# A change to a kernel

A Trainium2 kernel in raw Bass. Each change is traced through the code before it is run; then its result is given, and at the end why.

## The inputs

From the reference program:

~~~python
kernel_name = 'mk_decoder_postln_d1_seqx_r8_8b29e0'
~~~

The reference program's inputs, by name, type and shape:

~~~text
x: float32 [4, 256, 256]
itok_BxS_13_99985: int32 [4, 256]
ctx_2048: float32 [4, 256, 256]
L0_attn_Wq: float32 [256, 256]
L0_attn_bq: float32 [256]
L0_attn_Wk: float32 [256, 64]
L0_attn_bk: float32 [64]
L0_attn_Wv: float32 [256, 64]
L0_attn_bv: float32 [64]
L0_attn_Wo: float32 [256, 256]
L0_attn_bo: float32 [256]
L0_ffn_W_up: float32 [256, 256]
L0_ffn_W_down: float32 [256, 256]
L0_ffn_W_gate: float32 [8, 256]
L0_ffn_W_expert: float32 [256, 256]
~~~

## The kernel

This version passes the check below. Parts that the changes do not touch are left out, as marked.

~~~python
from contextlib import ExitStack
import numpy as np
import concourse.bass as bass
from concourse import mybir
F32 = mybir.dt.float32
F32R = mybir.dt.float32r
BF16 = mybir.dt.bfloat16
I32 = mybir.dt.int32
ALU = mybir.AluOpType
ACT = mybir.ActivationFunctionType
AX = mybir.AxisListType
P = 128
B, S, D = 4, 256, 256
NT = S // P
ND = D // P
H, G = 16, 4
R = H // G
HD = D // H
KVW = G * HD
E = 4
VOCAB = 12500
TPE = VOCAB // E
NG = 8
EPS = 1e-5
MASK = -4.0e9
SCALE = float(HD) ** -0.5
QPARTS = (0, 0, 0, 1, 1, 2)
KPARTS = (0, 1, 2, 0, 1, 0)
NPART = len(QPARTS)
KQ = NPART * HD
HB = P // HD
NQB = H // HB
UNITS = 3
VW = 2 * HD
def steps():
    yield "xsplit", 0, 0
    for b in (0, 1):
        yield from (("project", b, 0), ("project", b, 1), ("split", b, 0), ("project", b, 2),
                    ("split", b, 1), ("low", b, 0), ("xsplit", b + 1, 0), ("split", b, 2), ("low", b, 1),
                    ("project", b, 3), ("low", b, 2))
    yield from (("max", 0, u) for u in range(UNITS * G))
    yield "maxrow", 0, 0
    for b in range(B + 2):
        o, p, m, n = b - 2, b - 1, b + 1, b + 2
        between = (
            (("heads", p, 0), ("project", n, 0), ("heads", p, 1)),
            (("x2t", o, 0), ("project", n, 1), ("split", n, 0), ("x2t", o, 1)),
            (("attnt", p, 0), ("attnt", p, 1), ("low", n, 0), ("split", n, 1), ("up", o, 0)),
            (("wo", p, 0), ("wo", p, 1), ("low", n, 1)),
            (("gate", o, 0), ("norm1", p, 0), ("norm1", p, 1), ("gate", o, 1)),
            (("x1t", p, 0), ("mix", o, 0), ("x1t", p, 1), ("mix", o, 1), ("project", n, 2)),
            (("expert", p, 0), ("ffn", o, 0)),
            (("expert", p, 1), ("ffn", o, 1), ("split", n, 2)),
            (("down", p, 0), ("norm3", o, 0), ("expert", p, 2)),
# ... lines 55 to 65 left out
SHARED = 3
SHARED_USES = {"project": 1, "maxrow": 1, "pv": 1, "heads": 1, "attnt": 1, "wo": 1, "x1t": 1, "expert": 1, "x2t": 1,
               "up": 1, "gate": 1, "ffn": 1}
def shared_use():
    n, first = 0, {}
    for s in steps():
        first[s] = n
        n += SHARED_USES.get(s[0], 0)
    return first
def decoder_layer(nc, a):
    first_use = shared_use()
    with ExitStack() as ctx:
        def sb(name, shape, dt=F32):
            return ctx.enter_context(nc.sbuf_tensor(name, shape, dt))
        def bank(name, shape):
            return ctx.enter_context(nc.psum_tensor(name, shape, F32))
        def sem(name):
            return ctx.enter_context(nc.semaphore(name))
# ... lines 84 to 100 left out
        w_gx_hi, w_gx_lo = sb("w_gx_hi", [P, ND, D + NG], F32R), sb("w_gx_lo", [P, ND, D + NG], F32R)
        w_dn = sb("w_dn", [P, ND, D])
        half_power = sb("half_power", [P, NT])
        tok = sb("tok", [P, B * S], I32)
        route = sb("route", [P, E, B * S], BF16)
        x_bo = sb("x_bo", [P, B * NT, D])
        xt = sb("xt", [P, ND, 2, S])
        xt_hi, xt_lo = sb("xt_hi", [P, ND, 2, S], F32R), sb("xt_lo", [P, ND, 2, S], F32R)
        rc, rs = sb("rc", [P, 2, S]), sb("rs", [P, 2, S])
        qk_rot, qk_rest = sb("qk_rot", [P, 3, S]), sb("qk_rest", [P, 3, S])
        qk_parts = sb("qk_parts", [P, 3, 3, S], BF16)
        q_st = sb("q_st", [KQ + 1, 2, H, S], BF16)
        k_st = sb("k_st", [KQ + 1, 3, G, S], BF16)
        v_st = sb("v_st", [P, 2, NT, G, VW])
# ... lines 115 to 125 left out
        x1, x2 = sb("x1", [P, NT, D]), sb("x2", [P, NT, D])
        x1t_hi, x1t_lo = sb("x1t_hi", [P, ND, S], F32R), sb("x1t_lo", [P, ND, S], F32R)
        x2t_hi, x2t_lo = sb("x2t_hi", [P, ND, S], F32R), sb("x2t_lo", [P, ND, S], F32R)
        th, sq = sb("th", [P, 2, ND, S]), sb("sq", [P, 2, ND, S])
        hid = sb("hid", [P, 2, ND, S])
        up_t = sb("up_t", [P, ND, S])
        top = sb("top", [P, NT, 8])
        gd, ge, gs, gr, gw, gt = (sb(n, [P, NT]) for n in ("gd", "ge", "gs", "gr", "gw", "gt"))
        moe, moe_x = sb("moe", [P, NT, D]), sb("moe_x", [P, NT, D])
# ... lines 135 to 141 left out
        names = ("w_qk_hi w_qk_lo xt_hi xt_lo w_ex_hi w_ex_lo w_ffn_hi w_ffn_lo consts pool_consts route_ge route_mid "
                 "route_done x_bo_done proj_mm v_mm rope_cos rope_sin rot_done hi_part rest_done mid_part parts_done "
                 "max_mm max_red mxt_mm score_mm exp_done masked_done pv_mm heads_mm "
                 "rden_done attn_mm wo_mm x1_done x1t_mm x1t_hi_done "
                 "gate_mm tanh_done sqr_done hid_done down_mm  x2_done x2t_mm x2t_hi_done up_mm "
                 "gx_mm top_done gdiff_done gexp_done gsum_done grec_done gw_done moe_x_done ffn_mm "
                 "y_done").split()
        s = {n: sem(n) for n in names}
        z_done, stats_done, mv_done, veps_done, rstd_done = (
            [sem(f"{n}{k}") for k in range(3)] for n in ("z_done", "stats_done", "mv_done", "veps_done", "rstd_done"))
        moved = [sem(f"moved{i}") for i in range(3)]
        mx_moved = [sem(f"mx_moved{i}") for i in range(2)]
        stored = [sem(f"stored{i}") for i in range(2)]
        shared_read = [sem(f"shared_read{i}") for i in range(SHARED)]
        MOVED = 16 * NPART
        def take_shared(pe, step, k=0):
            n = first_use[step] + k
            if n >= SHARED:
                pe.wait_ge(shared_read[n % SHARED], n // SHARED)
            return shared[n % SHARED]
        def shared_of(step, k=0):
            n = first_use[step] + k
            return shared[n % SHARED], shared_read[n % SHARED], n // SHARED + 1
        def wait_shared(eng, step, k=0):
            _, read, value = shared_of(step, k)
            eng.wait_ge(read, value)
        def three_pass(pe, out, w_hi, w_lo, m_hi, m_lo):
            n = len(w_hi)
            for k in range(n):
                pe.matmul(out, w_hi[k], m_hi[k], start=(k == 0), stop=False)
                pe.matmul(out, w_hi[k], m_lo[k], start=False, stop=False)
                last = pe.matmul(out, w_lo[k], m_hi[k], start=False, stop=(k == n - 1))
            return last
        block = ctx.enter_context(nc.Block())
        @block.sync
        def _(sp):
            def load(dst, src, signal):
                sp.dma_start(dst, src).then_inc(signal, 16)
            w_qk_view = a["w_qk"].rearrange("(k p) n -> p k n", p=P)
            load(w_qk[:, :, 0:P], w_qk_view[:, :, 0:P], ld["w_k"])
            xt_view = a["x_t"].rearrange("(k p) (b s) -> p k b s", p=P, b=B)
            load(xt[:, :, 0, :], xt_view[:, :, 0, :], ld_xt[0])
            load(w_qk[:, :, P:5 * P], w_qk_view[:, :, P:5 * P], ld["w_q"])
            load(cos[:, :], a["cos"], ld["tabs"])
            load(sin[:, :], a["sin"], ld["tabs"])
            load(rope_k[:, :], a["rope_k"], ld["tabs"])
            load(b_qk[:, :], a["b_qk"], ld["tabs"])
            load(w_v[:, :, :], a["w_v"].rearrange("(k p) n -> p k n", p=P), ld["w_v"])
            load(bv_all[:, :, :], a["b_v"].rearrange("(o t n) -> o t n", o=1, t=1).to_broadcast([P, NT, KVW]),
                 ld["w_v"])
            load(xt[:, :, 1, :], xt_view[:, :, 1, :], ld_xt[1])
            load(causal[:, :, :], a["causal"].rearrange("p (r k) -> p r k", r=R), ld["mask"])
            load(ident_bf[:, :], a["ident_bf"], ld["mask"])
            load(ident[:, :], a["ident"], ld["mask"])
            load(tok[:, :], a["tok"].rearrange("b s -> (b s)").rearrange("(o n) -> o n", o=1)
                 .to_broadcast([P, B * S]), ld["tok"])
            load(w_ex[:, :, :, :], a["w_ex"].rearrange("(k p) (e f) -> p k e f", p=P, e=E), ld["w_ex"])
            load(x_bo[:, :, :], a["x"].rearrange("(t p) d -> p t d", p=P), ld["x"])
            load(bo_all[:, :], a["b_o"].rearrange("(o n) -> o n", o=1).to_broadcast([P, D]), ld["x"])
            load(w_o[:, :, :], a["w_o"].rearrange("(k p) n -> p k n", p=P), ld["w_o"])
            load(w_up[:, :, :], a["w_up"].rearrange("(k p) n -> p k n", p=P), ld["w_ffn"])
            load(w_gx[:, :, :], a["w_gx"].rearrange("(k p) n -> p k n", p=P), ld["w_ffn"])
            load(w_dn[:, :, :], a["w_dn"].rearrange("(k p) n -> p k n", p=P), ld["w_ffn"])
            for step in steps():
                name, b, i = step
                c = b % 2
                if name == "project" and i == 3 and b + 2 < B:
                    sp.wait_ge(s["v_mm"], b + 1)
                    sp.wait_ge(s["xt_lo"], b + 1)
                    load(xt[:, :, c, :], xt_view[:, :, b + 2, :], ld_xt[b + 2])
                elif name == "low":
                    sp.wait_ge(s["parts_done"], 3 * b + i + 1)
                    read = (UNITS * G * (b - 2), UNITS * G * (b - 2) + UNITS * G // 2, UNITS * G * (b - 1))[i]
                    if b >= (3, 2, 2)[i]:
                        sp.wait_ge(s["score_mm"], read)
                    for n in range(NPART):
                        rows = slice(n * HD, (n + 1) * HD)
                        if i:
                            dst = q_st[rows, c, HB * (i - 1):HB * i, :]
                            src = qk_parts[:, i, QPARTS[n], :]
                        else:
                            dst = k_st[rows, b % 3, :, :]
                            src = qk_parts[0:KVW, i, KPARTS[n], :]
                        sp.dma_start(dst, src).then_inc(moved[i], 16)
                elif name == "maxrow":
                    wait_shared(sp, step)
                    sp.dma_start(q_st[KQ:KQ + 1, c, :, :], neg_mx[:, c, :]).then_inc(mx_moved[c], 16)
                elif name == "norm3":
                    sp.wait_ge(s["y_done"], NT * b + i + 1)
                    t = NT * b + i
                    sp.dma_start(a["out"][t * P:(t + 1) * P, :], y_out[:, c, i, :]).then_inc(stored[c], 16)
            sp.wait_ge(stored[0], 16 * NT * 2)
            sp.wait_ge(stored[1], 16 * NT * 2)
        @block.tensor
        def _(pe):
            for step in steps():
# ... lines 238 to 262 left out
                elif name == "max":
                    g, u = divmod(i, UNITS)
                    if i == 0:
                        pe.wait_ge(moved[0], MOVED * (b + 1))
                        pe.wait_ge(moved[1], MOVED * (b + 1))
                        pe.wait_ge(ld["mask"], 48)
                    if i == UNITS * G // 2:
                        pe.wait_ge(moved[2], MOVED * (b + 1))
                    n = UNITS * G * b + i
                    if n >= 2:
                        pe.wait_ge(s["max_red"], n - 1)
# ... lines 274 to 307 left out
                elif name == "pv":
                    ps = take_shared(pe, step)
                    wait_shared(pe, ("project", b, 3))
                    pe.wait_ge(s["exp_done"], UNITS * G * (b + 1))
                    pe.wait_ge(s["masked_done"], 2 * G * (b + 1))
# ... lines 313 to 348 left out
                elif name == "expert":
                    ps = take_shared(pe, step)
                    pe.wait_ge(s["w_ex_lo"], 1)
                    for t in range(NT):
                        wait_shared(pe, ("x1t", b, t))
                    for m in range(ND):
                        cols = slice(m * P, (m + 1) * P)
                        last = three_pass(pe, ps[:, m * S:(m + 1) * S],
# ... lines 357 to 359 left out
                                          [x1t_lo[:, k, :] for k in range(ND)])
                    last.then_inc(s["gate_mm"], 1)
                elif name == "down":
                    n = E * b + i
                    pe.wait_ge(s["hid_done"], n + 1)
                    if i == 0 and b:
                        pe.wait_ge(z_done[1], b)
                    for t in range(NT):
                        for k in range(ND):
                            last = pe.matmul(down_ps[:, t, :], hid[:, n % 2, k, t * P:(t + 1) * P],
                                             w_ex[:, k, i, :], start=(i == 0 and k == 0 and t == 0),
                                             stop=(i == E - 1 and k == ND - 1), skip_group_check=True)
                    last.then_inc(s["down_mm"], 1)
                elif name == "up":
                    ps = take_shared(pe, step)
                    pe.wait_ge(s["w_ffn_lo"], 2)
                    for t in range(NT):
                        wait_shared(pe, ("x2t", b, t))
                    for m in range(ND):
                        cols = slice(m * P, (m + 1) * P)
                        last = three_pass(pe, ps[:, m * S:(m + 1) * S],
# ... lines 381 to 383 left out
                                          [x2t_lo[:, k, :] for k in range(ND)])
                    last.then_inc(s["up_mm"], 1)
                elif name == "gate":
                    ps = take_shared(pe, step)
                    tt = slice(i * P, (i + 1) * P)
                    three_pass(pe, ps[:, 0:D + NG],
                               [x2t_hi[:, k, tt] for k in range(ND)], [x2t_lo[:, k, tt] for k in range(ND)],
                               [w_gx_hi[:, k, :] for k in range(ND)], [w_gx_lo[:, k, :] for k in range(ND)],
                               ).then_inc(s["gx_mm"], 1)
                elif name == "ffn":
                    ps = take_shared(pe, step)
                    wait_shared(pe, ("up", b, 0))
                    for k in range(ND):
                        last = pe.matmul(ps[:, 0:D], up_t[:, k, i * P:(i + 1) * P], w_dn[:, k, :],
# ... lines 398 to 400 left out
        def _(act):
            for n, cols in enumerate((slice(0, P), slice(P, 5 * P))):
                act.wait_ge(ld[("w_k", "w_q")[n]], 16)
                act.activation(w_qk_hi[:, :, cols], w_qk[:, :, cols], ACT.Copy).then_inc(s["w_qk_hi"], 1)
            def ffn_highs():
                act.wait_ge(ld["w_ffn"], 48)
                for w, hi in ((w_up, w_up_hi), (w_gx, w_gx_hi)):
                    act.activation(hi[:, :, :], w[:, :, :], ACT.Copy).then_inc(s["w_ffn_hi"], 1)
            def expert_highs():
                act.wait_ge(ld["w_ex"], 16)
                act.activation(w_ex_hi[:, :, :, :], w_ex[:, :, :, :], ACT.Copy).then_inc(s["w_ex_hi"], 1)
            for step in steps():
                name, b, i = step
# ... lines 414 to 420 left out
                       .then_inc(s["exp_done"], 1)
                elif name == "project" and i < 3:
                    act.wait_ge(s["rot_done"], 3 * b + i + 1)
                    if b:
                        act.wait_ge(moved[i], MOVED * b)
                    rows = slice(0, P if i else KVW)
                    act.activation(qk_parts[rows, i, 0, :], qk_rot[rows, i, :], ACT.Copy)\
                       .then_inc(s["hi_part"], 1)
                elif name == "split":
                    rows = slice(0, P if i else KVW)
                    act.wait_ge(s["rest_done"], 3 * b + i + 1)
                    act.activation(qk_parts[rows, i, 1, :], qk_rest[rows, i, :], ACT.Copy)\
                       .then_inc(s["mid_part"], 1)
                elif name == "maxrow":
                    ps, read, _ = shared_of(step)
                    act.wait_ge(s["mxt_mm"], b + 1)
                    if b >= 2:
                        act.wait_ge(mx_moved[c], 16 * (b // 2))
                    act.activation(neg_mx[:, c, :], ps[0:H, 0:S], ACT.Copy, scale=-1.0).then_inc(read, 1)
                    if b == 0:
                        expert_highs()
                        ffn_highs()
                elif name == "pv":
                    n = NT * b + i
                    ps, read, _ = shared_of(step)
                    act.wait_ge(s["pv_mm"], n + 1)
                    if b:
                        act.wait_ge(s["heads_mm"], n - NT + 1)
                    act.activation(heads_t[:, i, :], ps[:, :], ACT.Copy).then_inc(read, 1)
                elif name == "attnt":
                    n = NT * b + i
# ... lines 452 to 455 left out
                    act.activation(attn_t[:, i, :, :], ps[:, 0:D].rearrange("p (k q) -> p k q", k=ND),
                                   ACT.Copy).then_inc(read, 1)
                elif name in ("x1t", "x2t"):
                    ps, _, _ = shared_of(step)
                    act.wait_ge(s[name + "_mm"], NT * b + i + 1)
                    if b and name == "x1t":
                        act.wait_ge(s["gate_mm"], E * b)
                    if b and name == "x2t":
                        act.wait_ge(s["gx_mm"], NT * b)
                    hi = x1t_hi if name == "x1t" else x2t_hi
                    act.activation(hi[:, :, i * P:(i + 1) * P], ps[:, 0:D].rearrange("p (k q) -> p k q", k=ND),
                                   ACT.Copy).then_inc(s[name + "_hi_done"], 1)
                elif name == "expert":
                    n = E * b + i
                    ps, read, _ = shared_of(step)
                    act.wait_ge(s["gate_mm"], n + 1)
                    if n >= 2:
                        act.wait_ge(s["hid_done"], n - 1)
                    g = ps[:, :].rearrange("p (m q) -> p m q", m=ND)
                    act.activation(th[:, n % 2, :, :], g, ACT.Tanh, scale=0.5).then_inc(s["tanh_done"], 1)
                    act.activation(sq[:, n % 2, :, :], g, ACT.Square).then_inc(read, 1)
                elif name == "up":
                    ps, read, _ = shared_of(step)
                    act.wait_ge(s["up_mm"], b + 1)
                    if b:
                        act.wait_ge(s["ffn_mm"], NT * b)
                    act.activation(up_t[:, :, :], ps[:, :].rearrange("p (m q) -> p m q", m=ND),
                                   ACT.Relu).then_inc(read, 1)
                elif name == "gate":
                    n = NT * b + i
                    act.wait_ge(s["gdiff_done"], n + 1)
                    if b:
                        act.wait_ge(s["gw_done"], n - NT + 1)
                    act.activation(ge[:, i:i + 1], gd[:, i:i + 1], ACT.Exp).then_inc(s["gexp_done"], 1)
                elif name == "mix":
                    n = NT * b + i
                    ps, read, _ = shared_of(("gate", b, i))
                    act.wait_ge(s["gw_done"], n + 1)
                    if b:
                        act.wait_ge(s["moe_x_done"], n - NT + 1)
                    act.activation(moe[:, i, :], ps[:, 0:D], ACT.Copy, scale=gw[:, i:i + 1]).then_inc(read, 1)
        @block.vector
        def _(dve):
            dve.memset(v_st[:, :, :, :, :], 1.0).then_inc(s["consts"], 1)
            def moments(k, b, t):
                n = NT * b + t + 1
                dve.bn_stats(stats[:, k, t, :], z[:, k, t, :]).then_inc(stats_done[k], 1)
                dve.wait_ge(stats_done[k], n)
                if b:
                    dve.wait_ge(rstd_done[k], n - NT)
                dve.bn_aggr(mv[:, k, t, :], stats[:, k, t, :]).then_inc(mv_done[k], 1)
            def normalise(k, b, t, out, signal):
                dve.wait_ge(rstd_done[k], NT * b + t + 1)
                dve.tensor_scalar(out, z[:, k, t, :], mv[:, k, t, 0:1], rstd[:, k, t:t + 1],
                                  ALU.subtract, ALU.mult).then_inc(signal, 1)
            for step in steps():
                name, b, i = step
# ... lines 513 to 527 left out
                elif name == "project":
# ... lines 529 to 536 left out
                    if i in (1, 2):
                        dve.scalar_tensor_tensor(out=rc[:, n % 2, :], in0=ps[:, 0:S],
                                                 scalar=b_qk[:, 2 * i - 1:2 * i], in1=cos[:, :],
                                                 op0=ALU.add, op1=ALU.mult).then_inc(s["rope_cos"], 1)
                        dve.scalar_tensor_tensor(out=rs[:, n % 2, :], in0=ps[:, S:2 * S],
                                                 scalar=b_qk[:, 2 * i:2 * i + 1], in1=sin[:, :],
                                                 op0=ALU.add, op1=ALU.mult).then_inc(read, 1)
                    elif i == 0:
                        dve.scalar_tensor_tensor(out=rc[0:KVW, n % 2, :], in0=ps[0:KVW, 0:S],
                                                 scalar=b_qk[0:KVW, 0:1], in1=rope_k[0:KVW, :],
                                                 op0=ALU.add, op1=ALU.mult).then_inc(s["rope_cos"], 1)
                        dve.scalar_tensor_tensor(out=rs[0:KVW, n % 2, :], in0=ps[KVW:P, 0:S],
                                                 scalar=b_qk[KVW:P, 0:1], in1=rope_k[KVW:P, :],
                                                 op0=ALU.add, op1=ALU.mult).then_inc(read, 1)
                    if i < 3:
                        dve.wait_ge(s["rope_cos"], n + 1)
                        dve.wait_ge(shared_of(step)[1], shared_of(step)[2])
                        if b:
                            dve.wait_ge(s["rest_done"], 3 * b + i - 2)
                            dve.wait_ge(s["hi_part"], 3 * b + i - 2)
                        dve.tensor_tensor(qk_rot[rows, i, :], rc[rows, n % 2, :], rs[rows, n % 2, :],
                                          ALU.add).then_inc(s["rot_done"], 1)
                    else:
                        dve.wait_ge(s["v_mm"], b + 1)
# ... lines 561 to 565 left out
                        dve.tensor_tensor(v_st[:, c, :, :, 0:HD],
                                          ps[:, 0:NT * KVW].rearrange("p (t g d) -> p t g d", t=NT, g=G),
                                          bv_all[:, :, :].rearrange("p t (g d) -> p t g d", g=G),
                                          ALU.add).then_inc(read, 1)
                elif name == "split":
                    rows = slice(0, P if i else KVW)
                    dve.wait_ge(s["hi_part"], 3 * b + i + 1)
                    if b:
                        dve.wait_ge(s["parts_done"], 3 * b + i - 2)
                        dve.wait_ge(s["mid_part"], 3 * b + i - 2)
                    dve.tensor_tensor(qk_rest[rows, i, :], qk_rot[rows, i, :], qk_parts[rows, i, 0, :],
                                      ALU.subtract).then_inc(s["rest_done"], 1)
                elif name == "low":
                    rows = slice(0, P if i else KVW)
                    dve.wait_ge(s["mid_part"], 3 * b + i + 1)
                    dve.tensor_tensor(qk_parts[rows, i, 2, :], qk_rest[rows, i, :], qk_parts[rows, i, 1, :],
                                      ALU.subtract).then_inc(s["parts_done"], 1)
                elif name == "max":
                    if b >= 2 and i == 0:
# ... lines 585 to 589 left out
                    dve.tensor_reduce(mx[:, c, int(u > 0), h:h + nh],
                                      max_ps[n % 2][:, :].rearrange("p (h k) -> p h k", h=nh),
                                      AX.X, ALU.max).then_inc(s["max_red"], 1)
                elif name == "maxrow" and b == 0:
                    dve.wait_ge(s["w_ex_hi"], 1)
                    dve.tensor_tensor(w_ex_lo[:, :, :, :], w_ex[:, :, :, :], w_ex_hi[:, :, :, :].bitcast(F32),
                                      ALU.subtract).then_inc(s["w_ex_lo"], 1)
                    dve.wait_ge(ld["tok"], 16)
                    dve.tensor_scalar(route[:, 0, :], tok[:, :], float(TPE), 0.5, ALU.is_lt, ALU.mult)\
                       .then_inc(s["route_ge"], 1)
                    for e in range(1, E):
                        dve.tensor_scalar(route[:, e, :], tok[:, :], float(e * TPE), 0.5, ALU.is_ge,
                                          ALU.mult).then_inc(s["route_ge"], 1)
                    dve.wait_ge(s["route_ge"], E)
                    for e in range(1, E - 1):
                        dve.tensor_tensor(route[:, e, :], route[:, e, :], route[:, e + 1, :],
                                          ALU.subtract).then_inc(s["route_done"], 1)
                        dve.wait_ge(s["route_done"], e)
                elif name == "maxrow" and b == 1:
                    dve.wait_ge(s["w_ffn_hi"], 2)
                    for w, hi, lo in ((w_up, w_up_hi, w_up_lo), (w_gx, w_gx_hi, w_gx_lo)):
                        dve.tensor_tensor(lo[:, :, :], w[:, :, :], hi[:, :, :].bitcast(F32),
                                          ALU.subtract).then_inc(s["w_ffn_lo"], 1)
                elif name == "heads":
                    n = NT * b + i
# ... lines 615 to 621 left out
                    dve.tensor_tensor(attn[:, i, :].rearrange("p (g r d) -> p r g d", r=R, g=G),
                                      view[:, :, :, 0:HD],
                                      rden[:, i, :, :].unsqueeze(3).to_broadcast([P, R, G, HD]),
                                      ALU.mult).then_inc(read, 1)
                elif name == "wo":
                    n = NT * b + i
# ... lines 628 to 630 left out
                    if b:
                        dve.wait_ge(s["x1_done"], n - NT + 1)
                    dve.tensor_tensor(z[:, 0, i, :], ps[:, 0:D], x_bo[:, n, :], ALU.add).then_inc(read, 1)
                    dve.wait_ge(read, value)
                    moments(0, b, i)
# ... lines 636 to 646 left out
                                      hi[:, :, i * P:(i + 1) * P].bitcast(F32), ALU.subtract).then_inc(read, 1)
                elif name == "expert":
                    n = E * b + i
                    dve.wait_ge(s["tanh_done"], n + 1)
                    dve.wait_ge(s["sqr_done"], n + 1)
                    if n >= 2:
                        dve.wait_ge(s["down_mm"], n - 1)
                    dve.scalar_tensor_tensor(out=hid[:, n % 2, :, :].rearrange("p k q -> p (k q)"),
                                             in0=th[:, n % 2, :, :].rearrange("p k q -> p (k q)"), scalar=1.0,
                                             in1=sq[:, n % 2, :, :].rearrange("p k q -> p (k q)"),
                                             op0=ALU.add, op1=ALU.mult).then_inc(s["hid_done"], 1)
                elif name == "down" and i == E - 1:
                    dve.wait_ge(s["down_mm"], E * (b + 1))
                    dve.wait_ge(s["x1_done"], NT * (b + 1))
                    if b:
                        dve.wait_ge(s["x2_done"], NT * b)
                    dve.tensor_tensor(z[:, 1, :, :], down_ps[:, :, :], x1[:, :, :], ALU.add).then_inc(z_done[1], 1)
                    dve.wait_ge(z_done[1], b + 1)
                    for t in range(NT):
                        moments(1, b, t)
                elif name == "norm2":
                    n = NT * b + i
                    if b:
                        dve.wait_ge(s["x2t_mm"], n - NT + 1)
                        dve.wait_ge(s["moe_x_done"], n - NT + 1)
                    normalise(1, b, i, x2[:, i, :], s["x2_done"])
                elif name == "gate":
# ... lines 674 to 681 left out
                elif name == "mix":
                    n = NT * b + i
                    j = slice(i, i + 1)
                    dve.wait_ge(s["gexp_done"], n + 1)
                    dve.tensor_scalar(gs[:, j], ge[:, j], 1.0, None, ALU.add).then_inc(s["gsum_done"], 1)
                    dve.wait_ge(s["gsum_done"], n + 1)
                    dve.reciprocal(gr[:, j], gs[:, j]).then_inc(s["grec_done"], 1)
                    dve.wait_ge(s["grec_done"], n + 1)
                    if b:
                        wait_shared(dve, ("gate", b - 1, i))
                    dve.scalar_tensor_tensor(out=gw[:, j], in0=ge[:, j], scalar=gr[:, j], in1=gr[:, j],
                                             op0=ALU.mult, op1=ALU.add).then_inc(s["gw_done"], 1)
                elif name == "ffn":
                    n = NT * b + i
                    ps, read, value = shared_of(step)
                    dve.wait_ge(s["ffn_mm"], n + 1)
                    dve.wait_ge(s["moe_x_done"], n + 1)
                    if b:
                        dve.wait_ge(s["y_done"], n - NT + 1)
                    dve.tensor_tensor(z[:, 2, i, :], ps[:, 0:D], moe_x[:, i, :], ALU.add).then_inc(read, 1)
                    dve.wait_ge(read, value)
                    moments(2, b, i)
# ... lines 704 to 708 left out
        def _(pool):
            pool.memset(k_st[KQ:KQ + 1, :, :, :], 1.0).then_inc(s["pool_consts"], 1)
            pool.wait_ge(s["pool_consts"], 1)
            pool.memset(half_power[:, :], -0.5).then_inc(s["pool_consts"], 1)
            pool.wait_ge(s["pool_consts"], 2)
            def power(k, b, t):
                n = NT * b + t + 1
                pool.wait_ge(mv_done[k], n)
                pool.tensor_scalar(veps[:, k, t:t + 1], mv[:, k, t, 1:2], EPS, None, ALU.add)\
                    .then_inc(veps_done[k], 1)
                pool.wait_ge(veps_done[k], n)
                if b:
                    pool.wait_ge(s[("x1_done", "x2_done", "y_done")[k]], n - NT)
                pool.tensor_tensor(rstd[:, k, t:t + 1], veps[:, k, t:t + 1], half_power[:, t:t + 1], ALU.pow)\
                    .then_inc(rstd_done[k], 1)
            for step in steps():
                name, b, i = step
                if name == "maxrow":
                    pool.wait_ge(ld["x"], 32)
                    for t in range(NT):
                        last = pool.tensor_tensor(x_bo[:, NT * b + t, :], x_bo[:, NT * b + t, :], bo_all[:, :],
                                                  ALU.add)
                    last.then_inc(s["x_bo_done"], 1)
                elif name == "probs":
                    if i % UNITS != 1:
                        pool.wait_ge(s["exp_done"], UNITS * G * b + i + 1)
                        block_p = probs[:, i, :].rearrange("p (h q) -> p h q", h=R)
                        pool.affine_select(out=block_p, in_=block_p, compare_op=ALU.is_ge, fill=0.0, base=0,
                                           pattern=[[0, R], [1, P]], channel_multiplier=-1)\
                            .then_inc(s["masked_done"], 1)
                elif name == "wo":
                    power(0, b, i)
                elif name == "expert":
                    n = E * b + i
                    if n == 0:
                        pool.wait_ge(s["route_ge"], E)
                        pool.wait_ge(s["route_done"], E - 2)
                    wait_shared(pool, step)
                    for k in range(ND):
                        last = pool.tensor_tensor(sq[:, n % 2, k, :], sq[:, n % 2, k, :],
                                                  route[:, i, b * S:(b + 1) * S], ALU.mult)
                    last.then_inc(s["sqr_done"], 1)
                elif name == "down" and i == E - 1:
                    for t in range(NT):
                        power(1, b, t)
                elif name == "mix":
                    n = NT * b + i
                    wait_shared(pool, ("gate", b, i))
                    pool.wait_ge(s["x2_done"], n + 1)
                    if b:
                        wait_shared(pool, ("ffn", b - 1, i))
                    pool.tensor_tensor(moe_x[:, i, :], moe[:, i, :], x2[:, i, :], ALU.add)\
                        .then_inc(s["moe_x_done"], 1)
                elif name == "ffn":
                    power(2, b, i)
def rope_tables():
    inv = (1.0 / np.float32(1000000.0) ** (np.arange(0, HD, 2, dtype=np.float32) / np.float32(HD))).astype(np.float32)
    ang = np.arange(S, dtype=np.float32)[None, :] * inv[:, None]
    cos = np.concatenate([np.cos(ang), np.cos(ang)]).astype(np.float32)
    sin = np.concatenate([-np.sin(ang), np.sin(ang)]).astype(np.float32)
    k = np.concatenate([np.repeat(cos, G, 0), np.repeat(sin, G, 0)])
    return np.repeat(cos, HB, 0), np.repeat(sin, HB, 0), k
def by_dim(w, heads):
    w = w.reshape(w.shape[0], heads, HD)
    both = w, np.concatenate([w[:, :, HD // 2:], w[:, :, :HD // 2]], -1)
    return [v.transpose(0, 2, 1).reshape(w.shape[0], -1) for v in both]
def qk_columns(wq, wk):
    blocks = by_dim(wk, G)
    for i in range(NQB):
        blocks += by_dim(wq[:, i * P:(i + 1) * P], HB)
    return np.concatenate(blocks, 1)
def kernel(x, itok_BxS_13_99985, ctx_2048, L0_attn_Wq, L0_attn_bq, L0_attn_Wk, L0_attn_bk, L0_attn_Wv,
# ... lines 781 to 784 left out
    x, tok, ctx = (np.asarray(v) for v in (x, itok_BxS_13_99985, ctx_2048))
    wq, bq, wk, bk, wv, bv, wo, bo = (np.asarray(v) for v in (
        L0_attn_Wq, L0_attn_bq, L0_attn_Wk, L0_attn_bk, L0_attn_Wv, L0_attn_bv, L0_attn_Wo, L0_attn_bo))
# ... lines 788 to 791 left out
    arrays = {
# ... lines 793 to 805 left out
        "causal": np.tile(mask, (1, R)).astype(ml_dtypes.bfloat16),
# ... lines 807 to 809 left out
    a = {k[3:]: nc.dram_tensor(k, v.shape, mybir.dt.from_np(v.dtype), kind="ExternalInput").ap()
         for k, v in arrays.items()}
    a["out"] = nc.dram_tensor("out", (B * S, D), F32, kind="ExternalOutput").ap()
# ... lines 813 to 816 left out
~~~

## The check

Each version is built for the chip and then run in the instruction-level simulator with its race detector on. The run must end, and the outputs must be finite and agree with the reference within bounds. A version can fail by a data race, a semaphore race, a deadlock, NaN or inf, wrong values, a read of memory that it has not written, or a refusal by the build. The simulator fills memory that was never written with NaN and refuses most reads of bytes that still belong to an earlier tile.

## Change 1, to the kernel above

~~~diff
--- before.py
+++ after.py
@@ -37,7 +37,7 @@
     for b in (0, 1):
         yield from (("project", b, 0), ("project", b, 1), ("split", b, 0), ("project", b, 2),
                     ("split", b, 1), ("low", b, 0), ("xsplit", b + 1, 0), ("split", b, 2), ("low", b, 1),
-                    ("project", b, 3), ("low", b, 2))
+                    ("project", b, 3), ("low", b, 2), ("weights", b, 0))
     yield from (("max", 0, u) for u in range(UNITS * G))
     yield "maxrow", 0, 0
     for b in range(B + 2):
@@ -45,10 +45,10 @@
         between = (
             (("heads", p, 0), ("project", n, 0), ("heads", p, 1)),
             (("x2t", o, 0), ("project", n, 1), ("split", n, 0), ("x2t", o, 1)),
-            (("attnt", p, 0), ("attnt", p, 1), ("low", n, 0), ("split", n, 1), ("up", o, 0)),
-            (("wo", p, 0), ("wo", p, 1), ("low", n, 1)),
-            (("gate", o, 0), ("norm1", p, 0), ("norm1", p, 1), ("gate", o, 1)),
-            (("x1t", p, 0), ("mix", o, 0), ("x1t", p, 1), ("mix", o, 1), ("project", n, 2)),
+            (("attnt", p, 0), ("attnt", p, 1), ("low", n, 0), ("split", n, 1), ("gate", o, 0)),
+            (("wo", p, 0), ("wo", p, 1), ("low", n, 1), ("gate", o, 1)),
+            (("up", o, 0), ("norm1", p, 0), ("norm1", p, 1)),
+            (("x1t", p, 0), ("x1t", p, 1), ("mix", o, 0), ("mix", o, 1), ("project", n, 2)),
             (("expert", p, 0), ("ffn", o, 0)),
             (("expert", p, 1), ("ffn", o, 1), ("split", n, 2)),
             (("down", p, 0), ("norm3", o, 0), ("expert", p, 2)),
@@ -101,14 +101,13 @@
         w_gx_hi, w_gx_lo = sb("w_gx_hi", [P, ND, D + NG], F32R), sb("w_gx_lo", [P, ND, D + NG], F32R)
         w_dn = sb("w_dn", [P, ND, D])
         half_power = sb("half_power", [P, NT])
-        tok = sb("tok", [P, B * S], I32)
         route = sb("route", [P, E, B * S], BF16)
         x_bo = sb("x_bo", [P, B * NT, D])
         xt = sb("xt", [P, ND, 2, S])
         xt_hi, xt_lo = sb("xt_hi", [P, ND, 2, S], F32R), sb("xt_lo", [P, ND, 2, S], F32R)
         rc, rs = sb("rc", [P, 2, S]), sb("rs", [P, 2, S])
         qk_rot, qk_rest = sb("qk_rot", [P, 3, S]), sb("qk_rest", [P, 3, S])
-        qk_parts = sb("qk_parts", [P, 3, 3, S], BF16)
+        qk_parts = sb("qk_parts", [P, 2, 3, 3, S], BF16)
         q_st = sb("q_st", [KQ + 1, 2, H, S], BF16)
         k_st = sb("k_st", [KQ + 1, 3, G, S], BF16)
         v_st = sb("v_st", [P, 2, NT, G, VW])
@@ -128,6 +127,7 @@
         x2t_hi, x2t_lo = sb("x2t_hi", [P, ND, S], F32R), sb("x2t_lo", [P, ND, S], F32R)
         th, sq = sb("th", [P, 2, ND, S]), sb("sq", [P, 2, ND, S])
         hid = sb("hid", [P, 2, ND, S])
+        tok = hid[:, :, :, :].rearrange("p a k q -> p (a k q)").bitcast(I32)
         up_t = sb("up_t", [P, ND, S])
         top = sb("top", [P, NT, 8])
         gd, ge, gs, gr, gw, gt = (sb(n, [P, NT]) for n in ("gd", "ge", "gs", "gr", "gw", "gt"))
@@ -143,13 +143,13 @@
                  "route_done x_bo_done proj_mm v_mm rope_cos rope_sin rot_done hi_part rest_done mid_part parts_done "
                  "max_mm max_red mxt_mm score_mm exp_done masked_done pv_mm heads_mm "
                  "rden_done attn_mm wo_mm x1_done x1t_mm x1t_hi_done "
-                 "gate_mm tanh_done sqr_done hid_done down_mm  x2_done x2t_mm x2t_hi_done up_mm "
+                 "gate_mm sq_done sqr_done hid_done down_mm  x2_done x2t_mm x2t_hi_done up_mm "
                  "gx_mm top_done gdiff_done gexp_done gsum_done grec_done gw_done moe_x_done ffn_mm "
                  "y_done").split()
         s = {n: sem(n) for n in names}
         z_done, stats_done, mv_done, veps_done, rstd_done = (
             [sem(f"{n}{k}") for k in range(3)] for n in ("z_done", "stats_done", "mv_done", "veps_done", "rstd_done"))
-        moved = [sem(f"moved{i}") for i in range(3)]
+        moved = [[sem(f"moved{i}_{c}") for c in range(2)] for i in range(3)]
         mx_moved = [sem(f"mx_moved{i}") for i in range(2)]
         stored = [sem(f"stored{i}") for i in range(2)]
         shared_read = [sem(f"shared_read{i}") for i in range(SHARED)]
@@ -193,7 +193,7 @@
             load(causal[:, :, :], a["causal"].rearrange("p (r k) -> p r k", r=R), ld["mask"])
             load(ident_bf[:, :], a["ident_bf"], ld["mask"])
             load(ident[:, :], a["ident"], ld["mask"])
-            load(tok[:, :], a["tok"].rearrange("b s -> (b s)").rearrange("(o n) -> o n", o=1)
+            load(tok, a["tok"].rearrange("b s -> (b s)").rearrange("(o n) -> o n", o=1)
                  .to_broadcast([P, B * S]), ld["tok"])
             load(w_ex[:, :, :, :], a["w_ex"].rearrange("(k p) (e f) -> p k e f", p=P, e=E), ld["w_ex"])
             load(x_bo[:, :, :], a["x"].rearrange("(t p) d -> p t d", p=P), ld["x"])
@@ -218,11 +218,11 @@
                         rows = slice(n * HD, (n + 1) * HD)
                         if i:
                             dst = q_st[rows, c, HB * (i - 1):HB * i, :]
-                            src = qk_parts[:, i, QPARTS[n], :]
+                            src = qk_parts[:, c, i, QPARTS[n], :]
                         else:
                             dst = k_st[rows, b % 3, :, :]
-                            src = qk_parts[0:KVW, i, KPARTS[n], :]
-                        sp.dma_start(dst, src).then_inc(moved[i], 16)
+                            src = qk_parts[0:KVW, c, i, KPARTS[n], :]
+                        sp.dma_start(dst, src).then_inc(moved[i][c], 16)
                 elif name == "maxrow":
                     wait_shared(sp, step)
                     sp.dma_start(q_st[KQ:KQ + 1, c, :, :], neg_mx[:, c, :]).then_inc(mx_moved[c], 16)
@@ -263,11 +263,11 @@
                 elif name == "max":
                     g, u = divmod(i, UNITS)
                     if i == 0:
-                        pe.wait_ge(moved[0], MOVED * (b + 1))
-                        pe.wait_ge(moved[1], MOVED * (b + 1))
+                        pe.wait_ge(moved[0][c], MOVED * (b // 2 + 1))
+                        pe.wait_ge(moved[1][c], MOVED * (b // 2 + 1))
                         pe.wait_ge(ld["mask"], 48)
                     if i == UNITS * G // 2:
-                        pe.wait_ge(moved[2], MOVED * (b + 1))
+                        pe.wait_ge(moved[2][c], MOVED * (b // 2 + 1))
                     n = UNITS * G * b + i
                     if n >= 2:
                         pe.wait_ge(s["max_red"], n - 1)
@@ -385,6 +385,8 @@
                     last.then_inc(s["up_mm"], 1)
                 elif name == "gate":
                     ps = take_shared(pe, step)
+                    pe.wait_ge(s["w_ffn_lo"], 2)
+                    wait_shared(pe, ("x2t", b, i))
                     tt = slice(i * P, (i + 1) * P)
                     three_pass(pe, ps[:, 0:D + NG],
                                [x2t_hi[:, k, tt] for k in range(ND)], [x2t_lo[:, k, tt] for k in range(ND)],
@@ -421,15 +423,15 @@
                        .then_inc(s["exp_done"], 1)
                 elif name == "project" and i < 3:
                     act.wait_ge(s["rot_done"], 3 * b + i + 1)
-                    if b:
-                        act.wait_ge(moved[i], MOVED * b)
+                    if b >= 2:
+                        act.wait_ge(moved[i][c], MOVED * (b // 2))
                     rows = slice(0, P if i else KVW)
-                    act.activation(qk_parts[rows, i, 0, :], qk_rot[rows, i, :], ACT.Copy)\
+                    act.activation(qk_parts[rows, c, i, 0, :], qk_rot[rows, i, :], ACT.Copy)\
                        .then_inc(s["hi_part"], 1)
                 elif name == "split":
                     rows = slice(0, P if i else KVW)
                     act.wait_ge(s["rest_done"], 3 * b + i + 1)
-                    act.activation(qk_parts[rows, i, 1, :], qk_rest[rows, i, :], ACT.Copy)\
+                    act.activation(qk_parts[rows, c, i, 1, :], qk_rest[rows, i, :], ACT.Copy)\
                        .then_inc(s["mid_part"], 1)
                 elif name == "maxrow":
                     ps, read, _ = shared_of(step)
@@ -437,9 +439,8 @@
                     if b >= 2:
                         act.wait_ge(mx_moved[c], 16 * (b // 2))
                     act.activation(neg_mx[:, c, :], ps[0:H, 0:S], ACT.Copy, scale=-1.0).then_inc(read, 1)
-                    if b == 0:
-                        expert_highs()
-                        ffn_highs()
+                elif name == "weights":
+                    (expert_highs, ffn_highs)[b]()
                 elif name == "pv":
                     n = NT * b + i
                     ps, read, _ = shared_of(step)
@@ -472,8 +473,8 @@
                     if n >= 2:
                         act.wait_ge(s["hid_done"], n - 1)
                     g = ps[:, :].rearrange("p (m q) -> p m q", m=ND)
-                    act.activation(th[:, n % 2, :, :], g, ACT.Tanh, scale=0.5).then_inc(s["tanh_done"], 1)
-                    act.activation(sq[:, n % 2, :, :], g, ACT.Square).then_inc(read, 1)
+                    act.activation(sq[:, n % 2, :, :], g, ACT.Square).then_inc(s["sq_done"], 1)
+                    act.activation(th[:, n % 2, :, :], g, ACT.Tanh, scale=0.5).then_inc(read, 1)
                 elif name == "up":
                     ps, read, _ = shared_of(step)
                     act.wait_ge(s["up_mm"], b + 1)
@@ -486,14 +487,10 @@
                     act.wait_ge(s["gdiff_done"], n + 1)
                     if b:
                         act.wait_ge(s["gw_done"], n - NT + 1)
+                        act.wait_ge(s["moe_x_done"], n - NT + 1)
                     act.activation(ge[:, i:i + 1], gd[:, i:i + 1], ACT.Exp).then_inc(s["gexp_done"], 1)
-                elif name == "mix":
-                    n = NT * b + i
-                    ps, read, _ = shared_of(("gate", b, i))
-                    act.wait_ge(s["gw_done"], n + 1)
-                    if b:
-                        act.wait_ge(s["moe_x_done"], n - NT + 1)
-                    act.activation(moe[:, i, :], ps[:, 0:D], ACT.Copy, scale=gw[:, i:i + 1]).then_inc(read, 1)
+                    ps, read, _ = shared_of(step)
+                    act.activation(moe[:, i, :], ps[:, 0:D], ACT.Copy).then_inc(read, 1)
         @block.vector
         def _(dve):
             dve.memset(v_st[:, :, :, :, :], 1.0).then_inc(s["consts"], 1)
@@ -573,12 +570,12 @@
                     if b:
                         dve.wait_ge(s["parts_done"], 3 * b + i - 2)
                         dve.wait_ge(s["mid_part"], 3 * b + i - 2)
-                    dve.tensor_tensor(qk_rest[rows, i, :], qk_rot[rows, i, :], qk_parts[rows, i, 0, :],
+                    dve.tensor_tensor(qk_rest[rows, i, :], qk_rot[rows, i, :], qk_parts[rows, c, i, 0, :],
                                       ALU.subtract).then_inc(s["rest_done"], 1)
                 elif name == "low":
                     rows = slice(0, P if i else KVW)
                     dve.wait_ge(s["mid_part"], 3 * b + i + 1)
-                    dve.tensor_tensor(qk_parts[rows, i, 2, :], qk_rest[rows, i, :], qk_parts[rows, i, 1, :],
+                    dve.tensor_tensor(qk_parts[rows, c, i, 2, :], qk_rest[rows, i, :], qk_parts[rows, c, i, 1, :],
                                       ALU.subtract).then_inc(s["parts_done"], 1)
                 elif name == "max":
                     if b >= 2 and i == 0:
@@ -590,22 +587,22 @@
                     dve.tensor_reduce(mx[:, c, int(u > 0), h:h + nh],
                                       max_ps[n % 2][:, :].rearrange("p (h k) -> p h k", h=nh),
                                       AX.X, ALU.max).then_inc(s["max_red"], 1)
-                elif name == "maxrow" and b == 0:
+                elif name == "weights" and b == 0:
                     dve.wait_ge(s["w_ex_hi"], 1)
                     dve.tensor_tensor(w_ex_lo[:, :, :, :], w_ex[:, :, :, :], w_ex_hi[:, :, :, :].bitcast(F32),
                                       ALU.subtract).then_inc(s["w_ex_lo"], 1)
                     dve.wait_ge(ld["tok"], 16)
-                    dve.tensor_scalar(route[:, 0, :], tok[:, :], float(TPE), 0.5, ALU.is_lt, ALU.mult)\
+                    dve.tensor_scalar(route[:, 0, :], tok, float(TPE), 0.5, ALU.is_lt, ALU.mult)\
                        .then_inc(s["route_ge"], 1)
                     for e in range(1, E):
-                        dve.tensor_scalar(route[:, e, :], tok[:, :], float(e * TPE), 0.5, ALU.is_ge,
+                        dve.tensor_scalar(route[:, e, :], tok, float(e * TPE), 0.5, ALU.is_ge,
                                           ALU.mult).then_inc(s["route_ge"], 1)
                     dve.wait_ge(s["route_ge"], E)
                     for e in range(1, E - 1):
                         dve.tensor_tensor(route[:, e, :], route[:, e, :], route[:, e + 1, :],
                                           ALU.subtract).then_inc(s["route_done"], 1)
                         dve.wait_ge(s["route_done"], e)
-                elif name == "maxrow" and b == 1:
+                elif name == "weights" and b == 1:
                     dve.wait_ge(s["w_ffn_hi"], 2)
                     for w, hi, lo in ((w_up, w_up_hi, w_up_lo), (w_gx, w_gx_hi, w_gx_lo)):
                         dve.tensor_tensor(lo[:, :, :], w[:, :, :], hi[:, :, :].bitcast(F32),
@@ -647,7 +644,7 @@
                                       hi[:, :, i * P:(i + 1) * P].bitcast(F32), ALU.subtract).then_inc(read, 1)
                 elif name == "expert":
                     n = E * b + i
-                    dve.wait_ge(s["tanh_done"], n + 1)
+                    wait_shared(dve, step)
                     dve.wait_ge(s["sqr_done"], n + 1)
                     if n >= 2:
                         dve.wait_ge(s["down_mm"], n - 1)
@@ -687,10 +684,13 @@
                     dve.wait_ge(s["gsum_done"], n + 1)
                     dve.reciprocal(gr[:, j], gs[:, j]).then_inc(s["grec_done"], 1)
                     dve.wait_ge(s["grec_done"], n + 1)
-                    if b:
-                        wait_shared(dve, ("gate", b - 1, i))
                     dve.scalar_tensor_tensor(out=gw[:, j], in0=ge[:, j], scalar=gr[:, j], in1=gr[:, j],
                                              op0=ALU.mult, op1=ALU.add).then_inc(s["gw_done"], 1)
+                    dve.wait_ge(s["gw_done"], n + 1)
+                    wait_shared(dve, ("gate", b, i))
+                    dve.scalar_tensor_tensor(out=moe_x[:, i, :], in0=moe[:, i, :], scalar=gw[:, j],
+                                             in1=x2[:, i, :], op0=ALU.mult, op1=ALU.add)\
+                       .then_inc(s["moe_x_done"], 1)
                 elif name == "ffn":
                     n = NT * b + i
                     ps, read, value = shared_of(step)
@@ -743,7 +743,7 @@
                     if n == 0:
                         pool.wait_ge(s["route_ge"], E)
                         pool.wait_ge(s["route_done"], E - 2)
-                    wait_shared(pool, step)
+                    pool.wait_ge(s["sq_done"], n + 1)
                     for k in range(ND):
                         last = pool.tensor_tensor(sq[:, n % 2, k, :], sq[:, n % 2, k, :],
                                                   route[:, i, b * S:(b + 1) * S], ALU.mult)
@@ -751,14 +751,6 @@
                 elif name == "down" and i == E - 1:
                     for t in range(NT):
                         power(1, b, t)
-                elif name == "mix":
-                    n = NT * b + i
-                    wait_shared(pool, ("gate", b, i))
-                    pool.wait_ge(s["x2_done"], n + 1)
-                    if b:
-                        wait_shared(pool, ("ffn", b - 1, i))
-                    pool.tensor_tensor(moe_x[:, i, :], moe[:, i, :], x2[:, i, :], ALU.add)\
-                        .then_inc(s["moe_x_done"], 1)
                 elif name == "ffn":
                     power(2, b, i)
 def rope_tables():
~~~

### Trace

1. The hunks, in order.
 - Steps: adds `("weights", b, 0)` for b = 0, 1. Both gates move ahead of `up`, and `x1t` 1 moves ahead of `mix` 0.
 - `tok` (4096 bytes per partition) becomes an I32 view of `hid`. `qk_parts` gains a parity dimension (+4608 bytes).
 - Semaphores: `tanh_done` becomes `sq_done`; `moved` becomes 3 x 2.
 - Sync: the `tok` load goes into the view; the moves read `qk_parts[:, c, ...]` and increment `moved[i][c]`.
 - PE: `max` waits on `moved[i][c]`; `gate` gains two waits.
 - ACT: `project`/`split` use parity c; weight highs move to `weights`; Square goes before Tanh; `gate` also copies the bank to `moe` and releases it; `mix` is gone.
 - DVE: `split`/`low` use c; `weights` replaces two `maxrow` branches; `expert` waits on the bank release; `mix` writes `moe_x`.
 - Pool: `expert` waits on `sq_done`; `mix` is gone.

2. `weights`. Can it block? ACT at b=0 waits `ld["w_ex"]` 16, and at b=1 `ld["w_ffn"]` 48. Sync issues all those loads before its step loop with no wait among them. DVE then waits `w_ex_hi` 1, which ACT increments at the same step, and `ld["tok"]` 16. The later `w_ffn_hi` 2 has two increments in `ffn_highs`. Consumers still wait `w_ex_lo` 1, `w_ffn_lo` 2, `route_ge` 4 and `route_done` 2. No wait here points to a later step.

3. `tok` over `hid`. The size is 2·2·256 = 1024 = B·S elements of 4 bytes, so shapes agree and the source and view share I32. The first writer is the DMA, ordered before the DVE reads by `dve.wait_ge(ld["tok"], 16)`. Could `hid` be overwritten early? Its only compute writer shown is DVE's `expert`, and DVE has already passed `dve.wait_ge(s["route_ge"], E)`, which all four readers increment. PE reads `hid` only after `hid_done`. The alias is ordered on both sides.

4. `qk_parts` by parity. b=0 and b=1 write c=0 and c=1 with no wait, as nothing preceded them. At b=2, ACT waits `moved[i][0]` ≥ 96·1, six DMAs of 16 from b=0, before writing part 0. At b=3, `moved[i][1]` ≥ 96. Parts 1 and 2 follow through `rest_done` and `mid_part`, so they stand behind the same wait.
 - Can counts of two batches mix on one semaphore? Batch 2's DMAs need `parts_done`, which follows ACT's wait for all 96 of batch 0. The Trainium skill's DMA page warns about two in-flight DMAs filling one count; here only the full total of one batch is waited for, and the next batch starts after it.
 - PE at b=2 waits 96·2, at b=1 96·1 on parity 1. All totals match.
 - Destinations: batches 0 and 1 may now be in flight together, but `q_st` uses c and `k_st` uses b % 3, so they are disjoint. The `score_mm` waits for reuse are untouched.
 - `qk_rot` and `qk_rest` stay single and keep their waits on `rest_done`, `hi_part`, `parts_done` and `mid_part`.
 - The `c` definitions of PE, ACT and DVE are in omitted lines; ACT's `neg_mx[:, c, :]` and DVE's `v_st[:, c, ...]` already use the name. PE's printed part does not show it.

5. `expert`. Square writes `sq`, increments `sq_done`; Pool waits `sq_done` n+1, multiplies in place, then increments `sqr_done`. Tanh carries `read`. DVE waits both `wait_shared(dve, step)`, which proves Tanh, and `sqr_done` n+1.
 - Reuse at n=2: ACT waits `hid_done` ≥ 1, so DVE has finished `th[0]`, `sq[0]`, and Pool before it.
 - Does PE get the bank back before Square has read it? Square is ahead of Tanh on ACT, whose queue the skill's PSUM page calls strict FIFO, and Tanh's completion releases the bank. Pool touches SBUF only.

6. Gate before `up`: operands. Formerly `up` waited for both x2t tiles and for `w_ffn_lo`; gate inherited that. Gate now has `pe.wait_ge(s["w_ffn_lo"], 2)` and `wait_shared(pe, ("x2t", b, i))`, and reads only columns `tt` of tile i. The x2t release is on the low subtraction, which reads the high part, so both parts are there. Closed.

7. Does `gx_mm` still protect `x2t_hi`? ACT's `x2t` waits `gx_mm` ≥ NT·b, and `up` of b-1 now comes after the gates, so that count no longer proves `up` has finished reading. At b=1: ACT itself passed `act.wait_ge(s["up_mm"], 1)` at `up` 0, earlier in its own stream. Also `x2t_mm` 3 comes from PE work after `up` 0, and the TensorE page states that matmuls complete in program order. For `x2t_lo`, DVE's waits are partly left out, but it subtracts `hi` of the same tile, so the value it needs follows ACT's write. The gap is covered twice.

8. Gate release by ACT. ACT waits `gdiff_done` n+1, then Exp, then copies `ps[:, 0:D]`. Is the matmul done, and is DVE off the bank? DVE's gate lines are left out; the names put `gx_mm`, `top_done` and `gdiff_done` in that chain, and the new copy leans on `gd` being formed after the bank read. The former release was behind `gw_done`, further down the same chain.
 - `moe` reuse: b=1, i=0, n=2: `moe_x_done` ≥ 1, DVE's read of `moe[:, 0]` for b=0. `ge` keeps `gw_done`.
 - Ring: gate o1's bank was held by gate o0 (gate, wo, wo, gate); gate o0's release needs DVE's gate o0 and the previous batch's mix, both earlier. `up` then needs wo p0's bank, released by DVE's `wo`. Every release comes at its own or an earlier step, so no cycle arises.

9. DVE `mix`. Order: `gexp_done`, `gsum_done`, `grec_done`, `gw_done`, then `wait_shared(dve, ("gate", b, i))`, proving `moe`. All three operands are SBUF F32, `gw[:, j]` is a [P, 1] scalar: legal. The result is moe·gw + x2, the same value as before up to rounding.
 - x2 is written by DVE too; the VectorE page warns that a same-engine read needs a semaphore. The dependence runs x2 through PE's x2t, `x2t` release, gate, `gdiff_done`, `gexp_done` back to DVE, so it is ordered (PE's own `x2_done` wait is in an omitted part).
 - `moe_x` overwrite: the last reader, `ffn` b-1, is followed by `dve.wait_ge(read, value)`. `gw` overwrite: `ffn` b-1 also waited `moe_x_done`, so its reader is finished.
 - The deleted Pool waits (`x2_done`, `ffn` release) protected only Pool's own write. `norm2` still waits `moe_x_done`, now incremented once per tile by DVE. Final total 8, one incrementer.

10. Remaining. Net SBUF growth is 512 bytes; the total cannot be formed. Three more semaphores leave the 256 on the core, of which some are reserved, unreached on the printed names. `x1t` 1 before `mix` 0: `mix` takes no bank, so the ring is unaffected by that. `ffn` on DVE follows `mix` and waits `moe_x_done` n+1.

11. Weighing. No printed line gives a race, cycle or stale read. The riskiest new access is ACT's copy from the gate bank, closed by `act.wait_ge(s["gdiff_done"], n + 1)` with part of its chain unseen; next is `x2t_hi` reuse, closed by `up_mm`. The small SBUF growth is the remaining doubt. The forecast is that the version will pass.

Verdict before the run: it passes the check (chance of passing: 88 in 100).

### Result

The version passed the check.

## Why change 1 passed

A near version failed with a data race:

~~~text
RaceCondition: Single-core race (core 0)
READ(x2t_hi) without proper synchronization with prior op WRITE(x2t_hi) which is Activation instruction #159, but this READ is only synchronized with Activation instructions through #158.
Prior Instruction I-1842 : ACT Activation wait:S[gx_mm]>=6 out=[dt.float32r@x2t_hi_set:[[512, 128], [256, 2], [1, 128]]] in=[dt.float32@shared1_set:[[512, 128], [1, 256]], 0, 1, 0] func=ActivationFunctionType.Copy  update:S[x2t_hi_done]++1
[cut]
~~~

From that version to this one:

~~~diff
--- before.py
+++ after.py
@@ -386,4 +386,6 @@
                 elif name == "gate":
                     ps = take_shared(pe, step)
+                    pe.wait_ge(s["w_ffn_lo"], 2)
+                    wait_shared(pe, ("x2t", b, i))
                     tt = slice(i * P, (i + 1) * P)
                     three_pass(pe, ps[:, 0:D + NG],
~~~

The version holds because the gates took their own ordering when they moved ahead of `up`. Before the move, `up` came first on PE and waited `pe.wait_ge(s["w_ffn_lo"], 2)` and, for both tiles, `wait_shared(pe, ("x2t", b, t))`; the later gates had no such lines and relied on `up`'s. With `gate` first, that cover is gone. `wait_shared(pe, ("x2t", b, i))` restores it: the `x2t` release comes from DVE's subtraction, which reads `hi` and writes the low part, so it stands after ACT's copy to `x2t_hi`. One tile is enough, since the gate reads only columns `tt`.

The near version lacks exactly these two lines, and its message names a READ of `x2t_hi` not ordered after Activation #159, whose `wait:S[gx_mm]>=6` is `NT * b` at b = 3. The printed part does not name the reader, but only `gate` differs between the two versions and `up` keeps its own `x2t` waits, so it is a matmul of that batch's `gate`. The `w_ffn_lo` wait is for a separate access, the first gate's read of `w_gx_lo`.

The deciding rule comes from the message and the code: a read of what another engine wrote needs a wait reaching the producing write, directly or through a third engine, as here through DVE's subtraction. PE program order says nothing of ACT's progress; the Trainium skill's overview likewise calls the engines independent processors joined only by semaphores.

The trace in hindsight. The forecast was right. Step 6 decided it: it saw that the gate "inherited" the waits of `up` and that the two new lines replace them, for the tile the gate reads. Step 11 ranked the gate bank copy as riskier, while the near run broke at the access of step 6.

One clause of step 9 is wrong: the deleted `pool.wait_ge(s["x2_done"], n + 1)` ordered Pool's read of `x2`, not its write. The conclusion stands, since Pool no longer does that addition and the step orders DVE's read of `x2` separately. Recounted: 96 is 16·6, growth 4608 − 4096 is 512 bytes, `moe_x_done` ends at 8.

Steps 4 (PE's `c`), 7 (`x2t_lo`), 8 (the `gx_mm` to `gdiff_done` chain and the ring) and 9 (PE's `x2_done` wait) rested partly on left-out lines. The pass settles the space total and, for the simulator, the ring and these chains; for a chip it does not settle the ring and these chains.

To carry over. When a step on one engine is moved ahead of another that carried the waits for both, list every operand the moved step reads and check that a wait, its own or an earlier one on that engine, still reaches each producer on another engine.
